# A change to a kernel

A Trainium2 kernel in Tile for eight cores. Each change is traced through the code before it is run; then its result is given, and at the end why.

## The inputs

From the reference program:

~~~python
kernel_name = 'mk_cond_seq_d2_seqx_r2_dd6e07'
~~~

The reference program's inputs, by name, type and shape, before any split over the cores:

~~~text
x: bfloat16 [8, 1024, 512]
cond_2048: bfloat16 [8, 1024]
mask_BxS_ff1: bfloat16 [8, 1024]
L0_cond_norm_w: bfloat16 [512]
L0_cond_norm_b: bfloat16 [512]
L0_cond_q_w: bfloat16 [512, 512]
L0_cond_q_b: bfloat16 [512]
L0_cond_k_w: bfloat16 [512, 512]
L0_cond_k_b: bfloat16 [512]
L0_cond_v_w: bfloat16 [512, 512]
L0_cond_v_b: bfloat16 [512]
L0_cond_emb_w: bfloat16 [1024, 1024]
L0_cond_emb_b: bfloat16 [1024]
L0_cond_sb_norm_w: bfloat16 [512]
L0_cond_sb_norm_b: bfloat16 [512]
L0_cond_out_w: bfloat16 [512, 512]
L0_cond_out_b: bfloat16 [512]
L1_cond_ln_g: bfloat16 [512]
L1_cond_ln_b: bfloat16 [512]
L1_cond_ada_w: bfloat16 [1536, 1024]
L1_cond_ada_b: bfloat16 [1536]
L1_cond_in_proj_w: bfloat16 [2048, 512]
L1_cond_conv_w: bfloat16 [1024, 4]
L1_cond_conv_b: bfloat16 [1024]
L1_cond_x_proj_w: bfloat16 [96, 1024]
L1_cond_dt_proj_w: bfloat16 [1024, 64]
L1_cond_dt_proj_b: bfloat16 [1024]
L1_cond_A_log: bfloat16 [1024, 16]
L1_cond_D_param: bfloat16 [1024]
L1_cond_out_proj_w: bfloat16 [512, 1024]
~~~

## The kernel

This version passes the check below. Parts that the changes do not touch are left out, as marked.

~~~python
import concourse.bass as bass
import concourse.tile as tile
from concourse import mybir
BF = mybir.dt.bfloat16
F32 = mybir.dt.float32
I32 = mybir.dt.int32
ALU = mybir.AluOpType
ACTF = mybir.ActivationFunctionType
AX = mybir.AxisListType
T = 1024
D = 512
H = 16
DI = 1024
N = 16
TB = 256
# ... lines 16 to 25 stand in the diff
        "x": (ax, None, None),
        "cond_2048": (ax, None),
        "mask_BxS_ff1": (ax, None),
    }
def kernel(tc, ins, outs):
    nc = tc.nc
    out_d = outs[0]
    V, S, G, PE, SY = nc.vector, nc.scalar, nc.gpsimd, nc.tensor, nc.sync
    from contextlib import ExitStack
    with ExitStack() as es:
        cp = es.enter_context(tc.sbuf_pool(name="const", bufs=1))
# ... lines 37 to 46 stand in the diff
        xs = su.tile([128, 8, D], BF, name="xs", bufs=1)
        x_r = ins["x"].rearrange("b (s p) d -> (b p) s d", p=128)
        for s in range(4):
            (SY if s % 2 == 0 else S).dma_start(out=xs[:, 2 * s:2 * s + 2, :], in_=x_r[:, 2 * s:2 * s + 2, :])
        vrow = su.tile([128, 2, 128], BF, name="vrow", bufs=1)
        V.memset(vrow[:].rearrange("p a c -> p (a c)"), 0.0)
        rows = {}
        def ld_rows(grp, items):
            r0 = 0
            for k, n in items:
                rows[k] = (grp, r0, n)
                if k in ("cond_2048", "mask_BxS_ff1"):
                    G.dma_start(out=vrow[r0:r0 + n, grp, :], in_=ins[k].rearrange("b (r c) -> (b r) c", c=128))
                elif k in ("L0_cond_q_b", "L0_cond_k_b"):
                    G.dma_start(out=vrow[r0:r0 + 5, grp, 0:96], in_=ins[k][0:480].rearrange("(r c) -> r c", c=96))
                    G.dma_start(out=vrow[r0 + 5:r0 + 6, grp, 0:32], in_=ins[k][480:512].rearrange("(r c) -> r c", c=32))
                else:
                    G.dma_start(out=vrow[r0:r0 + n, grp, :], in_=ins[k].rearrange("(r c) -> r c", c=128))
                r0 += n
            return r0
        NR0 = ld_rows(0, [("L0_cond_norm_w", 4), ("L0_cond_norm_b", 4), ("L0_cond_k_b", 6), ("L0_cond_q_b", 6),
                          ("mask_BxS_ff1", 8)])
        wk_ = su.tile([128, 4, D], BF, name="wk_", bufs=1)
        SY.dma_start(out=wk_[:], in_=ins["L0_cond_k_w"].rearrange("(k p) e -> p k e", p=128))
        wq_ = su.tile([128, 4, D], BF, name="wq_", bufs=1)
        S.dma_start(out=wq_[:], in_=ins["L0_cond_q_w"].rearrange("(k p) e -> p k e", p=128))
        mrow = su.tile([128, T], BF, name="mrow", bufs=1)
        S.dma_start(out=mrow[:], in_=ins["mask_BxS_ff1"].rearrange("b t -> (b t)").partition_broadcast(128))
        wv = su.tile([128, 4, D], BF, name="wv", bufs=1)
        SY.dma_start(out=wv[:], in_=ins["L0_cond_v_w"].rearrange("(k p) e -> p k e", p=128))
        ident = cp.tile([128, 128], BF, name="ident")
        V.memset(ident[:], 1.0)
        G.affine_select(out=ident[:], in_=ident[:], pattern=[[1, 128]], base=0, channel_multiplier=-1,
                        compare_op=ALU.is_equal, fill=0.0)
# ... lines 81 to 83 left out
        vbrow = su.tile([128, D], BF, name="vbrow", bufs=1)
        V.memset(vbrow[:], 0.0)
        SY.dma_start(out=vbrow[0:1, :], in_=ins["L0_cond_v_b"].rearrange("(o e) -> o e", o=1))
        NR1 = ld_rows(1, [("cond_2048", 8), ("L0_cond_sb_norm_w", 4), ("L0_cond_sb_norm_b", 4), ("L0_cond_emb_b", 8),
                          ("L1_cond_ln_g", 4), ("L1_cond_ln_b", 4), ("L1_cond_ada_b", 12), ("L1_cond_D_param", 8)])
        embw = su.tile([128, 8, DI], BF, name="embw", bufs=1)
        ew_r = ins["L0_cond_emb_w"].rearrange("(k p) e -> p k e", p=128)
        for c in range(2):
            SY.dma_start(out=embw[:, 4 * c:4 * c + 4, :], in_=ew_r[:, 4 * c:4 * c + 4, :])
        wo = cp.tile([128, 4, D], BF, name="wo")
        SY.dma_start(out=wo[:], in_=ins["L0_cond_out_w"].rearrange("(k p) e -> p k e", p=128))
        obrow = cp.tile([128, D], BF, name="obrow")
        V.memset(obrow[:], 0.0)
        SY.dma_start(out=obrow[0:1, :], in_=ins["L0_cond_out_b"].rearrange("(o e) -> o e", o=1))
        cbrow = cp.tile([128, DI], BF, name="cbrow")
        G.memset(cbrow[:], 0.0)
        SY.dma_start(out=cbrow[0:1, :], in_=ins["L1_cond_conv_b"].rearrange("(o e) -> o e", o=1))
        cw = cp.tile([128, 8, 4], BF, name="cw")
        SY.dma_start(out=cw[:], in_=ins["L1_cond_conv_w"].rearrange("(e p) k -> p e k", p=128))
        al = cp.tile([128, 8, N], BF, name="al")
        SY.dma_start(out=al[:], in_=ins["L1_cond_A_log"].rearrange("(e p) n -> p e n", p=128))
        cbc = su.tile([128, DI], BF, name="cbc", bufs=1)
        SY.dma_start(out=cbc[:], in_=ins["cond_2048"].rearrange("b t -> (b t)").partition_broadcast(128))
        def rstd_of(var_ap, n, name):
            v = at.tile([128, 8], F32, name=name + "_v", tag="rs_v")
            y = at.tile([128, 8], F32, name=name + "_y", tag="rs_y", bufs=4)
            t = at.tile([128, 8], F32, name=name + "_t", tag="rs_t")
            V.tensor_scalar(v[:, :n], var_ap, 1e-5, None, ALU.add)
            V.tensor_scalar(y[:, :n].bitcast(I32), v[:, :n].bitcast(I32), 1, None, ALU.arith_shift_right)
            V.tensor_scalar(y[:, :n].bitcast(I32), y[:, :n].bitcast(I32), -1.0, float(0x5F3759DF), ALU.mult, ALU.add)
            for _ in range(3):
                V.tensor_tensor(t[:, :n], y[:, :n], y[:, :n], ALU.mult)
                V.scalar_tensor_tensor(t[:, :n], t[:, :n], -0.5, v[:, :n], ALU.mult, ALU.mult)
                V.scalar_tensor_tensor(y[:, :n], t[:, :n], 1.5, y[:, :n], ALU.add, ALU.mult)
            return y
        st = su.tile([128, 8, 6], F32, name="st0", bufs=1)
        mv0 = su.tile([128, 8, 2], F32, name="mv0", bufs=1)
        xh = su.tile([128, 8, D], BF, name="xh", bufs=1)
        xT = su.tile([128, 4, T], BF, name="xT", bufs=1)
        for c in range(2):
            for s in range(4 * c, 4 * c + 4):
                V.bn_stats(st[:, s, :], xs[:, s, :])
                V.bn_aggr(mv0[:, s, :], st[:, s, :])
            rs0 = rstd_of(mv0[:, 4 * c:4 * c + 4, 1], 4, "ln0")
            for s in range(4 * c, 4 * c + 4):
                V.tensor_scalar(xh[:, s, :], xs[:, s, :], mv0[:, s, 0:1], rs0[:, s - 4 * c:s - 4 * c + 1],
                                ALU.subtract, ALU.mult)
# ... lines 131 to 140 left out
        for c in range(2):
            for k in range(4):
                pt = gen([128, 4, 128], BF, "xTp")
# ... lines 144 to 146 left out
                src = pt[:].rearrange("p s t -> p (s t)")
# ... lines 148 to 158 left out
        kT = cp.tile([98, 6, T], BF, name="kT")
        qT = cp.tile([96, 6, T], BF, name="qT")
        qz = cp.tile([98, H, TB], BF, name="qz")
# ... lines 162 to 169 left out
        cz = dr.tile([16, T], BF, name="cz", tag="cz", bufs=1)
        SY.dma_start(out=cz[:], in_=czs[:])
# ... lines 172 to 176 left out
        def qk_proj(t, half):
            m = 96 if t < 5 else 32
            for w, o, which in ((wk_, kT, 0), (wq_, qT, 1)):
                ps = gen([96, 512], F32, "qkp")
# ... lines 181 to 184 left out
                if which == 0:
                    S.activation(dst, ps[0:m, :], ACTF.Identity, bias=kb[0:m, t:t + 1])
                else:
                    V.tensor_scalar(dst, ps[0:m, :], qb[0:m, t:t + 1], None, ALU.add)
        va = cp.tile([128, 8, H, 33], BF, name="va")
        def v_proj(s):
            ps = gen([128, 512], F32, "vp")
            for k in range(4):
                PE.matmul(ps[:], xT[:, k, 128 * s:128 * s + 128], wv[:, k, :], start=(k == 0), stop=False)
            PE.matmul(ps[:], sel[:, 0:128], vbrow[:], start=False, stop=True)
            src = ps[:].rearrange("p (h c) -> p h c", c=32)
            if s % 2 == 0:
                V.tensor_scalar(va[:, s, :, 0:32], src, mv_[:, s:s + 1], None, ALU.mult)
            else:
                S.activation(va[:, s, :, 0:32], src, ACTF.Copy, scale=mv_[:, s:s + 1])
            G.tensor_copy(va[:, s, :, 32:33], mw[:, s:s + 1].unsqueeze(2).broadcast_to((128, H, 1)))
        sqp = gen([128, 2, 6, 8, 3], F32, "sqp")
        def norms(t):
            for w, o in ((0, qT), (1, kT)):
# ... lines 204 to 206 left out
                else:
                    S.activation(sq[:], o[0:96, t, :], ACTF.Square)
                for s in range(8):
                    PE.matmul(sqp[:, w, t, s, :], sq[:, 128 * s:128 * s + 128], blk3[:],
                              start=(t == 0 and w == 0 and s == 0), stop=True, skip_group_check=True)
# ... lines 212 to 220 left out
        mxp = gen([1, 2, 128], BF, "mxp")
        for w in range(2):
            PE.transpose(mxp[:, w, :], mx[:, w:w + 1], ident[:])
# ... lines 224 to 229 left out
        V.tensor_scalar(flagi[:], flag[:], -1.0, 1.0, ALU.mult, ALU.add)
# ... lines 231 to 238 left out
        def affine(name, wv_, bv_, sc, sh, half):
# ... lines 240 to 242 left out
            V.tensor_scalar(t1[:], sc, 1.0, None, ALU.add)
            V.tensor_tensor(a[:], wv_, t1[:], ALU.mult)
            V.tensor_tensor(b[:], bv_, t1[:], ALU.mult)
            V.tensor_tensor(b[:], b[:], sh, ALU.add)
# ... lines 247 to 249 left out
            return a, b
        cwf = cp.tile([128, 8, 4], F32, name="cwf")
        V.tensor_scalar(cwf[:], cw[:], 0.5, None, ALU.mult)
        cdg = cp.tile([128, 8, 4, 128], BF, name="cdg")
        ddg = cp.tile([128, 8, 128], BF, name="ddg")
        dpar = vec("L1_cond_D_param")
        for e in range(8):
            for k in range(4):
                G.tensor_scalar(cdg[:, e, k, :], ident[:], cwf[:, e, k:k + 1], 1.0, ALU.mult, ALU.mult)
            G.tensor_scalar(ddg[:, e, :], ident[:], dpar[:, e:e + 1], 1.0, ALU.mult, ALU.mult)
        nA = cp.tile([128, 8, N], F32, name="nA")
        S.activation(nA[:], al[:], ACTF.Exp)
        V.tensor_scalar(nA[:], nA[:], -1.0, None, ALU.mult)
        hl = cp.tile([128, 8, N], F32, name="hl")
        halo = cp.tile([128, 8, 3], BF, name="halo")
        G.memset(halo[:], 0.0)
        ybuf = {}
        nt_of = (6, 5, 5)
        def fill_q(t0):
# ... lines 269 to 306 stand in the diff
            V.tensor_scalar(mb[:], mrow[0:1, :], mmax[0:1, :], 1.0e6, ALU.subtract, ALU.mult)
            mbb = su.tile([1, T], BF, name="mbb", bufs=1)
            V.tensor_copy(mbb[:], mb[:])
            for t in range(6):
                SY.dma_start(out=kT[97:98, t, :], in_=mbb[:])
            V.memset(mw[:], 1.0)
            V.tensor_copy(mv_[:], vec("mask_BxS_ff1"))
            for s in range(8):
                v_proj(s)
            cm = su.tile([128, 8, 16], F32, name="cm", bufs=1)
            for i in range(NB):
                fill_q(i * TB)
                SY.dma_start(out=qz[96:97, :, :], in_=cz[:, i * TB:i * TB + TB].rearrange("(o h) t -> o h t", o=1))
                for s in range(NS):
                    for h in range(H):
                        m2 = su.tile([128, 2], F32, name="m2", tag="m2")
                        for half in range(2):
                            sp = gen([128, 512], F32, "smx")
                            PE.matmul(sp[:], qz[:, h, 128 * s:128 * s + 128], kT[:, h // 3, 512 * half:512 * half + 512],
                                      start=True, stop=True)
                            V.reduce_max(m2[:, half:half + 1], sp[:], AX.X)
                        V.tensor_tensor(cm[:, NS * i + s, h:h + 1], m2[:, 0:1], m2[:, 1:2], ALU.max)
            cmb = su.tile([128, 8, 16], BF, name="cmb", bufs=1)
            V.tensor_scalar(cmb[:], cm[:], -1.0, None, ALU.mult)
            for s in range(8):
                ct = gen([16, 128], BF, "ctp")
                PE.transpose(ct[:], cmb[:, s, :], ident[:])
                V.tensor_copy(czs[:, 128 * s:128 * s + 128], ct[:])
            SY.dma_start(out=cz[:], in_=czs[:])
        wip = cp.tile([128, 4, 2 * DI], BF, name="wip")
        wxp = cp.tile([128, 8, 96], BF, name="wxp")
        wdt = cp.tile([128, 8, 128], BF, name="wdt")
        wop = cp.tile([128, 8, D], BF, name="wop")
        adv = cp.tile([128, 12], F32, name="adv")
        ctb = su.tile([128, DI], BF, name="ctb", bufs=1)
        def p_cond():
            V.tensor_scalar(chalf[:], vec("cond_2048"), 0.5, None, ALU.mult)
            S.activation(cth[:], chalf[:], ACTF.Tanh)
            V.scalar_tensor_tensor(cb_[:], cth[:], 1.0, chalf[:], ALU.add, ALU.mult)
            S.activation(ctb[:], cbc[:], ACTF.Tanh, scale=0.5)
            V.scalar_tensor_tensor(ctb[:], ctb[:], 1.0, cbc[:], ALU.add, ALU.mult)
        def p_emb():
            eps_ = gen([128, 8], F32, "embps")
            for e in range(8):
                for k in range(8):
                    PE.matmul(eps_[:, e:e + 1], embw[:, k, 128 * e:128 * e + 128], cb_[:, k:k + 1],
                              start=(k == 0), stop=(k == 7))
            V.tensor_tensor(ev[:], eps_[:], vec("L0_cond_emb_b"), ALU.add)
            s0["ab"] = affine("s0", vec("L0_cond_sb_norm_w"), vec("L0_cond_sb_norm_b"), ev[:, 0:4], ev[:, 4:8], True)
        aws = {}
        def p_ada_ld(c):
            aw = su.tile([128, 2, DI], BF, name="aw", tag="aw", bufs=3)
            SY.dma_start(out=aw[:], in_=ins["L1_cond_ada_w"][256 * c:256 * c + 256, :].rearrange("(j p) c -> p j c", p=128))
            aws[c] = aw
        def p_ada(c, j):
            if j == 0:
                p_ada_ld(c)
            junk = su.tile([128, DI], BF, name="junk", bufs=1, tag="junk")
            e = 2 * c + j
            V.scalar_tensor_tensor(junk[:], aws[c][:, j, :], 0.5, ctb[:], ALU.mult, ALU.mult, accum_out=adv[:, e:e + 1])
            if e == 11:
                V.tensor_tensor(adv[:], adv[:], vec("L1_cond_ada_b"), ALU.add)
                s0["ab1"] = affine("s1", vec("L1_cond_ln_g"), vec("L1_cond_ln_b"), adv[:, 4:8], adv[:, 0:4], False)
        ipns = {}
        def p_wip(e):
            if e % 4 == 0:
                ipn = su.tile([128, 4, D], BF, name="ipn", tag="ipn", bufs=3)
                SY.dma_start(out=ipn[:], in_=ins["L1_cond_in_proj_w"][128 * e:128 * e + 512, :].rearrange(
                    "(j p) d -> p j d", p=128))
                ipns["t"] = ipn
            pt = gen([128, 4, 128], BF, "wtp")
            for k in range(4):
                PE.transpose(pt[:, k, :], ipns["t"][:, e % 4, 128 * k:128 * k + 128], ident[:])
            dst = wip[:, :, 128 * e:128 * e + 128]
            V.tensor_scalar(dst, pt[:], 1.0 if e < 8 else 0.5, None, ALU.mult)
        def p_small():
            nt = su.tile([96, DI], BF, name="xpn", bufs=1)
            SY.dma_start(out=nt[:], in_=ins["L1_cond_x_proj_w"][:, :])
            pt = gen([128, 8, 96], BF, "wtp2")
            for e in range(8):
                PE.transpose(pt[:, e, :], nt[:, 128 * e:128 * e + 128], ident[0:96, 0:96])
            V.tensor_copy(wxp[:], pt[:])
            nt = su.tile([128, 8, 128], BF, name="dtn", bufs=1)
            G.memset(nt[:].rearrange("p e r -> p (e r)"), 0.0)
            SY.dma_start(out=nt[:, :, 0:64], in_=ins["L1_cond_dt_proj_w"].rearrange("(e p) r -> p e r", p=128))
            SY.dma_start(out=nt[:, :, 96:97], in_=ins["L1_cond_dt_proj_b"].rearrange("(e p o) -> p e o", p=128, o=1))
            pt = gen([128, 8, 128], BF, "wtp3")
            for e in range(8):
                PE.transpose(pt[:, e, :], nt[:, e, :], ident[:])
            V.tensor_copy(wdt[:], pt[:])
            V.tensor_scalar(cbrow[:], cbrow[:], 0.5, None, ALU.mult)
        def p_wop(j):
            opn = su.tile([128, DI], BF, name="opn", tag="opn")
            SY.dma_start(out=opn[:], in_=ins["L1_cond_out_proj_w"][128 * j:128 * j + 128, :])
            V.tensor_scalar(opn[:], opn[:], adv[:, 8 + j:9 + j], None, ALU.mult)
            pt = gen([128, 8, 128], BF, "wtp4")
            for e in range(8):
                PE.transpose(pt[:, e, :], opn[:, 128 * e:128 * e + 128], ident[:])
            V.tensor_copy(wop[:, :, 128 * j:128 * j + 128], pt[:])
        prep = [p_cond, p_emb]
        prep += [lambda c=c, j=j: p_ada(c, j) for c in range(6) for j in range(2)]
# ... lines 408 to 418 stand in the diff
        s0a, s0b = s0["ab"]
        s1a, s1b = s0["ab1"]
# ... lines 421 to 618 stand in the diff
                mine = wk.tile([128, D], BF, name="mine", tag="mine")
# ... lines 620 to 628 stand in the diff
                        cc.remote_dma_broadcast_einops(every[:], mc, remote_sem=recv, repeat="R p f -> S p R f")
                        cc.wait_inc(recv, 16, acquire=[every[:]])
# ... lines 631 to 653 stand in the diff
~~~

## The check

Each version is built for the chip and then run in the instruction-level simulator with its race detector on. The run must end, and the outputs must be finite and agree with the reference within bounds. A version can fail by a data race, a semaphore race, a deadlock, NaN or inf, wrong values, a read of memory that it has not written, or a refusal by the build. The simulator fills memory that was never written with NaN and refuses most reads of bytes that still belong to an earlier tile. Tile gives a tile its slot at its first write; tiles of one tag take their slots in the order in which the code first writes them, while other ready work may be reordered; a deadlock over slots is found when the kernel is built.

## Change 1, to the kernel above

~~~diff
--- before.py
+++ after.py
@@ -16,10 +16,11 @@
 NB = T // TB
 NS = TB // 128
 NG = 4
-POOL_N = 16
 SAFE = 3600.0
-LEAD = 0.18
 BIG = 1.0e36
+DA_LEAD = 3
+CB = 5
+EV = 1
 def input_shard_spec():
     ax = ("core_a", "core_b", "hbm")
     return {
@@ -37,10 +38,14 @@
         at = es.enter_context(tc.sbuf_pool(name="attn", bufs=2))
         pS = es.enter_context(tc.tile_pool(name="pS", bufs=2, space=bass.MemoryType.PSUM))
         pB = es.enter_context(tc.tile_pool(name="pB", bufs=2, space=bass.MemoryType.PSUM))
-        pG = es.enter_context(tc.tile_pool(name="pG", bufs=4, space=bass.MemoryType.PSUM))
+        pY = es.enter_context(tc.tile_pool(name="pY", bufs=1, space=bass.MemoryType.PSUM))
+        pG = es.enter_context(tc.tile_pool(name="pG", bufs=2, space=bass.MemoryType.PSUM))
         dr = es.enter_context(tc.tile_pool(name="dram", bufs=2, space=bass.MemoryType.DRAM))
         def gen(shape, dt, name):
             return pG.tile(shape, dt, name=name, tag="gen")
+        def run(g):
+            for _ in g:
+                pass
         su_cm = tc.sbuf_pool(name="start", bufs=2)
         su = su_cm.__enter__()
         wk = su
@@ -269,38 +274,42 @@
             for a in range(3):
                 V.tensor_copy(qz[32 * a:32 * a + 32, a:a + 3 * nt_of[a] - 2:3, :],
                               qT[32 * a:32 * a + 32, 0:nt_of[a], t0:t0 + TB])
-        def attn_tasks(i, t0):
-            y = at.tile([128, NS, D], BF, name=f"y{i}", tag="y", bufs=2)
-            ybuf[i] = y
-            cur = {}
-            HG = 4
-            def prep():
-                fill_q(t0)
-                SY.dma_start(out=qz[96:97, :, :], in_=cz[:, t0:t0 + TB].rearrange("(o h) t -> o h t", o=1))
-            def unit(h, mg):
-                hh = h % HG
-                if hh == 0 and mg == 0:
-                    cur["ps"] = gen([128, NS, HG, 33], F32, "yps")
-                yp = cur["ps"]
-                sp = pS.tile([128, 2, TB], F32, name="sps", tag="S")
-                for g in range(2):
-                    m = 2 * mg + g
-                    PE.matmul(sp[:, g, :], kT[:, h // 3, 128 * m:128 * m + 128], qz[:, h, :], start=True, stop=True)
-                pe = at.tile([128, 2, TB], BF, name="pexp", tag="pexp", bufs=4)
-                S.activation(pe[:], sp[:], ACTF.Exp)
-                for g in range(2):
-                    m = 2 * mg + g
-                    for s in range(NS):
-                        PE.matmul(yp[:, s, hh, :], pe[:, g, 128 * s:128 * s + 128], va[:, m, h, :],
-                                  start=(hh == 0 and m == 0 and s == 0), stop=(m == 7), skip_group_check=True)
-                if hh == HG - 1 and mg == 3:
-                    h0 = h + 1 - HG
-                    rd = at.tile([128, NS, HG], F32, name="rden", tag="rden")
-                    V.reciprocal(rd[:], yp[:, :, :, 32])
-                    for s in range(NS):
-                        V.tensor_tensor(y[:, s, 32 * h0:32 * (h0 + HG)].rearrange("p (h c) -> p h c", c=32),
-                                        yp[:, s, :, 0:32], rd[:, s, :].unsqueeze(2).broadcast_to((128, HG, 32)), ALU.mult)
-            return [(0.5, prep)] + [(0.5, lambda h=h, mg=mg: unit(h, mg)) for h in range(H) for mg in range(4)]
+        HG = 7
+        def attn_prep(i):
+            ybuf[i] = at.tile([128, NS, D], BF, name=f"y{i}", tag="y", bufs=2)
+            fill_q(i * TB)
+            SY.dma_start(out=qz[96:97, :, :], in_=cz[:, i * TB:i * TB + TB].rearrange("(o h) t -> o h t", o=1))
+        cur = {}
+        def attn_unit(i, h, mg):
+            hh = h % HG
+            nh = min(HG, H - (h - hh))
+            sp = pS.tile([128, 2, TB], F32, name="sps", tag="S")
+            for g in range(2):
+                m = 2 * mg + g
+                PE.matmul(sp[:, g, :], kT[:, h // 3, 128 * m:128 * m + 128], qz[:, h, :], start=True, stop=True)
+            yield
+            pe = at.tile([128, 2, TB], BF, name="pexp", tag="pexp", bufs=4)
+            S.activation(pe[:], sp[:], ACTF.Exp)
+            yield
+            if hh == 0 and mg == 0:
+                cur["ps"] = pY.tile([128, NS, HG, 33], F32, name="yps", tag="yps")
+            yp = cur["ps"]
+            for g in range(2):
+                m = 2 * mg + g
+                for s in range(NS):
+                    PE.matmul(yp[:, s, hh, :], pe[:, g, 128 * s:128 * s + 128], va[:, m, h, :],
+                              start=(hh == 0 and m == 0 and s == 0), stop=(m == 7), skip_group_check=True)
+            if hh == nh - 1 and mg == 3:
+                h0 = h - hh
+                y = ybuf[i]
+                rd = at.tile([128, NS, HG], F32, name="rden", tag="rden")
+                V.reciprocal(rd[:, :, 0:nh], yp[:, :, 0:nh, 32])
+                for s in range(NS):
+                    V.tensor_tensor(y[:, s, 32 * h0:32 * (h0 + nh)].rearrange("p (h c) -> p h c", c=32),
+                                    yp[:, s, 0:nh, 0:32], rd[:, s, 0:nh].unsqueeze(2).broadcast_to((128, nh, 32)),
+                                    ALU.mult)
+        def attn_list(i):
+            return [(i, h, mg) for h in range(H) for mg in range(4)]
         fv = nc.values_load(flagi[0:1, 0:1], min_val=0, max_val=1)
         with tc.If(fv > 0):
             mb = su.tile([1, T], F32, name="mb", bufs=1)
@@ -408,11 +417,13 @@
         prep += [lambda e=e: p_wip(e) for e in range(16)]
         prep += [p_small]
         prep += [lambda j=j: p_wop(j) for j in range(4)]
-        a0t = attn_tasks(0, 0)
+        attn_prep(0)
+        units = attn_list(0)
         done = 0
-        for k, (_, f) in enumerate(a0t):
-            f()
-            want = len(prep) * (k + 1) // len(a0t)
+        for k, a in enumerate(units):
+            for _ in attn_unit(*a):
+                pass
+            want = len(prep) * (k + 1) // len(units)
             while done < want:
                 prep[done]()
                 done += 1
@@ -421,198 +432,266 @@
         B = {}
         su_cm.__exit__(None, None, None)
         wk = es.enter_context(tc.sbuf_pool(name="late", bufs=2, reuse_waits="tile"))
-        def front_tasks(i, t0):
-            q = {}
-            def layer_norm(src, name):
-                stt = wk.tile([128, NS, 6], F32, name="st", tag="st")
-                mv = wk.tile([128, NS, 2], F32, name="mv", tag="mv")
-                for s in range(NS):
-                    V.bn_stats(stt[:, s, :], src[:, s, :])
-                    V.bn_aggr(mv[:, s, :], stt[:, s, :])
-                rs = rstd_of(mv[:, :, 1], NS, name)
-                yn = wk.tile([128, NS, D], BF, name="yn", tag="yn", bufs=1)
-                for s in range(NS):
-                    V.tensor_scalar(yn[:, s, :], src[:, s, :], mv[:, s, 0:1], rs[:, s:s + 1], ALU.subtract, ALU.mult)
-                return yn
-            def l0a():
-                q["yn"] = layer_norm(ybuf[i], "lnb")
-                q["hT"] = wk.tile([128, 4, TB], BF, name="hT", tag="hT")
-                x1 = wk.tile([128, NS, D], BF, name="x1", tag="x1")
-                SY.dma_start(out=x1[:], in_=x_r[:, NS * i:NS * i + NS, :])
-                B[i] = dict(x1=x1, u={}, z={})
+        def layer_norm(src, name):
+            stt = wk.tile([128, NS, 6], F32, name="st", tag="st")
+            mv = wk.tile([128, NS, 2], F32, name="mv", tag="mv")
+            for s in range(NS):
+                V.bn_stats(stt[:, s, :], src[:, s, :])
+                V.bn_aggr(mv[:, s, :], stt[:, s, :])
+            rs = rstd_of(mv[:, :, 1], NS, name)
+            yn = wk.tile([128, NS, D], BF, name="yn", tag="yn", bufs=1)
+            for s in range(NS):
+                V.tensor_scalar(yn[:, s, :], src[:, s, :], mv[:, s, 0:1], rs[:, s:s + 1], ALU.subtract, ALU.mult)
+            return yn
+        def together(gens):
+            live = list(gens)
+            while live:
+                for g in list(live):
+                    try:
+                        next(g)
+                    except StopIteration:
+                        live.remove(g)
+                if live:
+                    yield
+        def staggered(gens, gap):
+            todo, live, n = list(gens), [], 0
+            while todo or live:
+                for g in list(live):
+                    try:
+                        next(g)
+                    except StopIteration:
+                        live.remove(g)
+                if todo and n % gap == 0:
+                    g = todo.pop(0)
+                    try:
+                        next(g)
+                        live.append(g)
+                    except StopIteration:
+                        pass
+                n += 1
+                if todo or live:
+                    yield
+        def tr4(src, k, name):
+            pt = gen([128, NS, 128], BF, name)
+            for s in range(NS):
+                PE.transpose(pt[:, s, :], src[:, s, 128 * k:128 * k + 128], ident[:])
+            return pt[:].rearrange("p s t -> p (s t)")
+        def front(i):
+            b = B[i] = dict(u={}, z={})
+            x1 = b["x1"] = wk.tile([128, NS, D], BF, name="x1", tag="x1", bufs=3)
+            SY.dma_start(out=x1[:], in_=x_r[:, NS * i:NS * i + NS, :])
+            yn = layer_norm(ybuf[i], "lnb")
+            hT = wk.tile([128, 4, TB], BF, name="hT", tag="hT")
+            yield
             def l0t(k):
-                pt = gen([128, NS, 128], BF, "ynp")
-                for s in range(NS):
-                    PE.transpose(pt[:, s, :], q["yn"][:, s, 128 * k:128 * k + 128], ident[:])
+                ptf = tr4(yn, k, "ynp")
+                yield
                 xh_ = wk.tile([128, TB], BF, name="xh_", tag="xh_")
                 th = wk.tile([128, TB], BF, name="th", tag="th")
-                ptf = pt[:].rearrange("p s t -> p (s t)")
                 S.activation(th[:], ptf, ACTF.Tanh, bias=s0b[:, k:k + 1], scale=s0a[:, k:k + 1])
                 V.tensor_scalar(xh_[:], ptf, s0a[:, k:k + 1], s0b[:, k:k + 1], ALU.mult, ALU.add)
-                V.scalar_tensor_tensor(q["hT"][:, k, :], th[:], 1.0, xh_[:], ALU.add, ALU.mult)
+                yield
+                V.scalar_tensor_tensor(hT[:, k, :], th[:], 1.0, xh_[:], ALU.add, ALU.mult)
+            yield from staggered([l0t(k) for k in range(4)], 1)
+            yield
             def l0b(s):
-                x1 = B[i]["x1"]
                 ps = gen([128, D], F32, "ops")
                 for k in range(4):
-                    PE.matmul(ps[:], q["hT"][:, k, 128 * s:128 * s + 128], wo[:, k, :], start=(k == 0), stop=False)
+                    PE.matmul(ps[:], hT[:, k, 128 * s:128 * s + 128], wo[:, k, :], start=(k == 0), stop=False)
                 PE.matmul(ps[:], sel[:, 0:128], obrow[:], start=False, stop=True)
+                yield
                 V.tensor_tensor(x1[:, s, :], ps[:], x1[:, s, :], ALU.add)
-            def l1a():
-                q["xn"] = layer_norm(B[i]["x1"], "lnc")
-                q["xnT"] = wk.tile([128, 4, TB], BF, name="xnT", tag="hT")
+            yield from staggered([l0b(s) for s in range(NS)], 1)
+            xn = layer_norm(x1, "lnc")
+            xnT = wk.tile([128, 4, TB], BF, name="xnT", tag="hT")
+            yield
             def l1t(k):
-                pt = gen([128, NS, 128], BF, "xnp")
-                for s in range(NS):
-                    PE.transpose(pt[:, s, :], q["xn"][:, s, 128 * k:128 * k + 128], ident[:])
-                S.activation(q["xnT"][:, k, :], pt[:].rearrange("p s t -> p (s t)"), ACTF.Identity,
-                             bias=s1b[:, k:k + 1], scale=s1a[:, k:k + 1])
-            def inx(e0):
-                u = B[i]["u"]
-                xin = wk.tile([128, 2, TB + 3], BF, name="xin", tag="xin")
-                ps = gen([128, 2, TB], F32, "ips")
+                ptf = tr4(xn, k, "xnp")
+                yield
+                S.activation(xnT[:, k, :], ptf, ACTF.Identity, bias=s1b[:, k:k + 1], scale=s1a[:, k:k + 1])
+            yield from staggered([l1t(k) for k in range(4)], 1)
+            yield
+            def inproj(ps, e0):
                 for g in range(2):
                     e = e0 + g
                     for k in range(4):
-                        PE.matmul(ps[:, g, :], wip[:, k, 128 * e:128 * e + 128], q["xnT"][:, k, :],
+                        PE.matmul(ps[:, g, :], wip[:, k, 128 * e:128 * e + 128], xnT[:, k, :],
                                   start=(k == 0), stop=(k == 3))
+            def inx(e0):
+                xin = wk.tile([128, 2, TB + 3], BF, name="xin", tag="xin")
+                ps = gen([128, 2, TB], F32, "ips")
+                inproj(ps, e0)
                 G.tensor_copy(xin[:, :, 0:3], halo[:, e0:e0 + 2, :])
+                yield
                 S.copy(xin[:, :, 3:TB + 3], ps[:])
-                G.tensor_copy(halo[:, e0:e0 + 2, :], xin[:, :, TB:TB + 3])
+                yield
+                if i + 1 < NB:
+                    G.tensor_copy(halo[:, e0:e0 + 2, :], xin[:, :, TB:TB + 3])
                 pc = gen([128, 2, TB], F32, "cps")
                 for g in range(2):
                     e = e0 + g
                     for k in range(4):
                         PE.matmul(pc[:, g, :], cdg[:, e, k, :], xin[:, g, k:k + TB], start=(k == 0), stop=False)
                     PE.matmul(pc[:, g, :], cbrow[:, 128 * e:128 * e + 128], sel[:], start=False, stop=True)
+                yield
                 th = wk.tile([128, 2, TB], BF, name="thu", tag="thu")
                 S.activation(th[:], pc[:], ACTF.Tanh)
+                yield
                 ut = wk.tile([128, 2, TB], BF, name="u", tag="u", bufs=6)
                 V.scalar_tensor_tensor(ut[:], th[:], 1.0, pc[:], ALU.add, ALU.mult)
                 for g in range(2):
-                    u[e0 + g] = ut[:, g, :]
+                    b["u"][e0 + g] = ut[:, g, :]
+            yield from staggered([inx(e) for e in range(0, 8, 2)], 3)
+            yield
+            ps = gen([96, TB], F32, "xdp")
+            for e in range(8):
+                PE.matmul(ps[:], wxp[:, e, :], b["u"][e], start=(e == 0), stop=(e == 7))
+            xd = wk.tile([128, TB], BF, name="xd", tag="xd")
+            G.memset(xd[96:128, :], 1.0)
+            yield
+            V.tensor_copy(xd[0:96, :], ps[:])
+            cd = dr.tile([16, TB], BF, name="cd", tag="cd", bufs=4)
+            SY.dma_start(out=cd[:], in_=xd[80:96, :])
+            yield
+            b["C"] = []
+            for g in range(N // NG):
+                Cb = wk.tile([128, NG, TB], BF, name="Cb", tag="Cb", bufs=CB)
+                SY.dma_start(out=Cb[:].rearrange("p n t -> p (n t)"),
+                             in_=cd[NG * g:NG * g + NG, :].rearrange("n t -> (n t)").partition_broadcast(128))
+                b["C"].append(Cb)
+            def bdiag():
+                bp = gen([128, NS, 128], BF, "btp")
+                for s in range(NS):
+                    PE.transpose(bp[:, s, :], xd[:, 128 * s:128 * s + 128], ident[:])
+                yield
+                Bt = wk.tile([128, NS, 16], BF, name="Bt", tag="Bt")
+                V.tensor_copy(Bt[:], bp[:, :, 64:80])
+                yield
+                b["dB"] = {}
+                for g in range(N // NG):
+                    for s in range(NS):
+                        dB = wk.tile([128, NG, 128], BF, name="dB", tag="dB", bufs=8 * NS)
+                        G.affine_select(out=dB[:], in_=Bt[:, s, NG * g:NG * g + NG].unsqueeze(2).broadcast_to((128, NG, 128)),
+                                        pattern=[[0, NG], [1, 128]], base=0, channel_multiplier=-1,
+                                        compare_op=ALU.is_equal, fill=0.0)
+                        b["dB"][g, s] = dB
+                        yield
+            def dtchain():
+                zr = wk.tile([128, 8, TB], BF, name="zr", tag="zr", bufs=1)
+                def dtp(e0):
+                    ps = gen([128, 2, TB], F32, "dtp")
+                    for g in range(2):
+                        PE.matmul(ps[:, g, :], wdt[:, e0 + g, :], xd[:], start=True, stop=True)
+                    yield
+                    S.copy(zr[:, e0:e0 + 2, :], ps[:])
+                yield from staggered([dtp(e) for e in range(0, 8, 2)], 1)
+                yield
+                dt_ = b["dt"] = wk.tile([128, 8, TB], BF, name="dt_", tag="dt_")
+                zf = zr[:].rearrange("p e t -> p (e t)")
+                df = dt_[:].rearrange("p e t -> p (e t)")
+                V.tensor_scalar(df, zf, 40.0, None, ALU.min)
+                yield
+                S.activation(df, df, ACTF.Exp)
+                yield
+                S.activation(df, df, ACTF.Ln, bias=1.0)
+                yield
+                yield
+                V.tensor_tensor(df, df, zf, ALU.max)
+                yield
+                du = wk.tile([128, 8, TB], BF, name="du", tag="zr", bufs=1)
+                if i > 0:
+                    a0 = b["a0"] = wk.tile([128, 8, N], F32, name="a0", tag="a0")
+                    G.tensor_tensor(a0[:], nA[:], dt_[:, :, 0:1].broadcast_to((128, 8, N)), ALU.mult)
+                for e in range(8):
+                    G.tensor_tensor(du[:, e, :], dt_[:, e, :], b["u"][e], ALU.mult)
+                    if e % 2 == 1:
+                        yield
+                    if e == 1 and i > 0:
+                        S.activation(a0[:], a0[:], ACTF.Exp)
+                G.memset(dt_[:, :, 0:1], BIG)
+                yield
+                b["dT"] = wk.tile([128, NS, DI], BF, name="dT", tag="dT")
+                def dtt(s):
+                    pt = gen([128, 8, 128], BF, "dup")
+                    for e in range(8):
+                        PE.transpose(pt[:, e, :], du[:, e, 128 * s:128 * s + 128], ident[:])
+                    yield
+                    V.tensor_copy(b["dT"][:, s, :], pt[:].rearrange("p e t -> p (e t)"))
+                yield from staggered([dtt(s) for s in range(NS)], 1)
             def inz(e0):
                 ps = gen([128, 2, TB], F32, "zps")
-                for g in range(2):
-                    e = 8 + e0 + g
-                    for k in range(4):
-                        PE.matmul(ps[:, g, :], wip[:, k, 128 * e:128 * e + 128], q["xnT"][:, k, :],
-                                  start=(k == 0), stop=(k == 3))
+                inproj(ps, 8 + e0)
+                yield
                 th = wk.tile([128, 2, TB], BF, name="thz", tag="thu")
                 S.activation(th[:], ps[:], ACTF.Tanh)
+                yield
                 zt = wk.tile([128, 2, TB], BF, name="z", tag="z", bufs=6)
                 V.scalar_tensor_tensor(zt[:], th[:], 1.0, ps[:], ALU.add, ALU.mult)
                 for g in range(2):
-                    B[i]["z"][e0 + g] = zt[:, g, :]
-            def xdbl():
-                u = B[i]["u"]
-                ps = gen([96, TB], F32, "xdp")
-                for e in range(8):
-                    PE.matmul(ps[:], wxp[:, e, :], u[e], start=(e == 0), stop=(e == 7))
-                xd = wk.tile([128, TB], BF, name="xd", tag="xd")
-                G.memset(xd[96:128, :], 1.0)
-                V.tensor_copy(xd[0:96, :], ps[:])
-                q["xd"] = xd
-                cd = dr.tile([16, TB], BF, name="cd", tag="cd")
-                SY.dma_start(out=cd[:], in_=xd[80:96, :])
-                B[i]["C"] = []
-                for g in range(N // NG):
-                    Cb = wk.tile([128, NG, TB], BF, name="Cb", tag="Cb", bufs=5)
-                    SY.dma_start(out=Cb[:].rearrange("p n t -> p (n t)"),
-                                 in_=cd[NG * g:NG * g + NG, :].rearrange("n t -> (n t)").partition_broadcast(128))
-                    B[i]["C"].append(Cb)
-                bp = gen([128, NS, 128], BF, "btp")
-                for s in range(NS):
-                    PE.transpose(bp[:, s, :], xd[:, 128 * s:128 * s + 128], ident[:])
-                Bt = wk.tile([128, NS, 16], BF, name="Bt", tag="Bt")
-                V.tensor_copy(Bt[:], bp[:, :, 64:80])
-                B[i]["dB"] = {}
-                for g in range(N // NG):
-                    for s in range(NS):
-                        dB = wk.tile([128, NG, 128], BF, name="dB", tag="dB", bufs=4 * NS + 3)
-                        G.affine_select(out=dB[:], in_=Bt[:, s, NG * g:NG * g + NG].unsqueeze(2).broadcast_to((128, NG, 128)),
-                                        pattern=[[0, NG], [1, 128]], base=0, channel_multiplier=-1,
-                                        compare_op=ALU.is_equal, fill=0.0)
-                        B[i]["dB"][g, s] = dB
-            def dtp(e0):
-                if e0 == 0:
-                    q["zr"] = wk.tile([128, 8, TB], BF, name="zr", tag="zr", bufs=1)
-                ps = gen([128, 2, TB], F32, "dtp")
-                for g in range(2):
-                    PE.matmul(ps[:, g, :], wdt[:, e0 + g, :], q["xd"][:], start=True, stop=True)
-                S.copy(q["zr"][:, e0:e0 + 2, :], ps[:])
-            def dtf():
-                dt_ = wk.tile([128, 8, TB], BF, name="dt_", tag="dt_")
-                zf = q["zr"][:].rearrange("p e t -> p (e t)")
-                df = dt_[:].rearrange("p e t -> p (e t)")
-                V.tensor_scalar(df, zf, 40.0, None, ALU.min)
-                S.activation(df, df, ACTF.Exp)
-                S.activation(df, df, ACTF.Ln, bias=1.0)
-                V.tensor_tensor(df, df, zf, ALU.max)
-                B[i]["dt"] = dt_
-                q["du"] = wk.tile([128, 8, TB], BF, name="du", tag="zr", bufs=1)
-                for e in range(8):
-                    G.tensor_tensor(q["du"][:, e, :], dt_[:, e, :], B[i]["u"][e], ALU.mult)
-                if i > 0:
-                    a0 = wk.tile([128, 8, N], F32, name="a0", tag="a0")
-                    G.tensor_tensor(a0[:], nA[:], dt_[:, :, 0:1].broadcast_to((128, 8, N)), ALU.mult)
-                    S.activation(a0[:], a0[:], ACTF.Exp)
-                    B[i]["a0"] = a0
-                G.memset(dt_[:, :, 0:1], BIG)
-            def dtt(s):
-                if s == 0:
-                    B[i]["dT"] = wk.tile([128, NS, DI], BF, name="dT", tag="dT")
-                pt = gen([128, 8, 128], BF, "dup")
-                for e in range(8):
-                    PE.transpose(pt[:, e, :], q["du"][:, e, 128 * s:128 * s + 128], ident[:])
-                V.tensor_copy(B[i]["dT"][:, s, :], pt[:].rearrange("p e t -> p (e t)"))
-            ts = [(2.0, l0a)] + [(0.6, lambda k=k: l0t(k)) for k in range(4)] + [(1.2, lambda s=s: l0b(s)) for s in range(NS)]
-            ts += [(2.0, l1a)] + [(0.5, lambda k=k: l1t(k)) for k in range(4)]
-            ts += [(2.0, lambda e=e: inx(e)) for e in range(0, 8, 2)]
-            ts += [(3.0, xdbl)] + [(0.7, lambda e=e: dtp(e)) for e in range(0, 8, 2)] + [(5.0, dtf)]
-            ts += [(1.0, lambda s=s: dtt(s)) for s in range(NS)]
-            ts += [(1.2, lambda e=e: inz(e)) for e in range(0, 8, 2)]
-            return ts
-        def scan(i, j, g):
-            b = B[i]
+                    b["z"][e0 + g] = zt[:, g, :]
+            def zchain():
+                for _ in range(4):
+                    yield
+                yield from staggered([inz(e) for e in range(0, 8, 2)], 3)
+            yield from together([dtchain(), bdiag(), zchain()])
+        NP = 64
+        def where(p):
+            i, r = divmod(p, NP)
+            j, r = divmod(r, 8)
+            return i, j, r // 2, 2 * (r % 2)
+        st_ = {}
+        def sc_c(i, j):
+            if i > 0:
+                c = st_["c", i, j] = wk.tile([128, N], BF, name="c", tag="c", bufs=3)
+                G.tensor_tensor(c[:], B[i]["a0"][:, j, :], hl[:, j, :], ALU.mult)
+        def sc_dA(p):
+            i, j, g, n0 = where(p)
+            dA = st_["dA", p] = wk.tile([128, 2, TB], F32, name="dA", tag="dA", bufs=DA_LEAD + 1)
+            for n in range(2):
+                nn = NG * g + n0 + n
+                S.activation(dA[:, n, :], B[i]["dt"][:, j, :], ACTF.Exp, scale=nA[:, j, nn:nn + 1])
+        def sc_b(p):
+            i, j, g, n0 = where(p)
+            bp = st_["b", p] = pB.tile([128, 2, TB], F32, name="bps", tag="b")
+            for s in range(NS):
+                for n in range(2):
+                    PE.matmul(bp[:, n, 128 * s:128 * s + 128], B[i]["dT"][:, s, 128 * j:128 * j + 128],
+                              B[i]["dB"][g, s][:, n0 + n, :], start=(s == 0 and n == 0), stop=(i == 0),
+                              skip_group_check=True)
+            if i > 0:
+                nn = NG * g + n0
+                PE.matmul(bp[:, :, 0], ident[:], st_["c", i, j][:, nn:nn + 2], start=False, stop=True,
+                          skip_group_check=True)
+        def sc_scan(p):
+            i, j, g, n0 = where(p)
+            if n0 == 0:
+                st_["h", i, j, g] = wk.tile([128, NG, TB], BF, name="h", tag="h", bufs=5)
+            h = st_["h", i, j, g]
+            V.tensor_tensor_scan(h[:, n0:n0 + 2, :].rearrange("p n t -> p (n t)"),
+                                 st_.pop(("dA", p))[:].rearrange("p n t -> p (n t)"),
+                                 st_.pop(("b", p))[:].rearrange("p n t -> p (n t)"), 0.0, ALU.mult, ALU.add)
+            if n0 == 2:
+                lo = NG * g
+                if i + 1 < NB:
+                    G.tensor_copy(hl[:, j, lo:lo + NG].unsqueeze(2), h[:, :, TB - 1:TB])
+                G.tensor_tensor(h[:], h[:], B[i]["C"][g][:], ALU.mult)
+        def sc_y(p):
+            i, j, g, n0 = where(p)
+            if n0 != 2:
+                return
             if g == 0:
-                b["yp"] = gen([128, TB], F32, "ysum")
-                PE.matmul(b["yp"][:], ddg[:, j, :], b["u"][j], start=True, stop=False)
-                if i > 0:
-                    b["c"] = wk.tile([128, N], BF, name="c", tag="c", bufs=3)
-                    G.tensor_tensor(b["c"][:], b["a0"][:, j, :], hl[:, j, :], ALU.mult)
-            yp = b["yp"]
-            h = wk.tile([128, NG, TB], BF, name="h", tag="h", bufs=5)
-            for n0 in range(0, NG, 2):
-                nn = NG * g + n0
-                dA = wk.tile([128, 2, TB], F32, name="dA", tag="dA", bufs=4)
-                for n in range(2):
-                    S.activation(dA[:, n, :], b["dt"][:, j, :], ACTF.Exp, scale=nA[:, j, nn + n:nn + n + 1])
-                bp = pB.tile([128, 2, TB], F32, name="bps", tag="b")
-                for s in range(NS):
-                    for n in range(2):
-                        PE.matmul(bp[:, n, 128 * s:128 * s + 128], b["dT"][:, s, 128 * j:128 * j + 128],
-                                  b["dB"][g, s][:, n0 + n, :], start=(s == 0 and n == 0), stop=(i == 0),
-                                  skip_group_check=True)
-                if i > 0:
-                    PE.matmul(bp[:, :, 0], ident[:], b["c"][:, nn:nn + 2], start=False, stop=True,
-                              skip_group_check=True)
-                V.tensor_tensor_scan(h[:, n0:n0 + 2, :].rearrange("p n t -> p (n t)"),
-                                     dA[:].rearrange("p n t -> p (n t)"), bp[:].rearrange("p n t -> p (n t)"),
-                                     0.0, ALU.mult, ALU.add)
-            lo = NG * g
-            if i + 1 < NB:
-                G.tensor_copy(hl[:, j, lo:lo + NG].unsqueeze(2), h[:, :, TB - 1:TB])
-            kp = max(0, min(NG, POOL_N - lo))
-            if kp > 0:
-                G.tensor_tensor(h[:, 0:kp, :], h[:, 0:kp, :], b["C"][g][:, 0:kp, :], ALU.mult)
-            if kp < NG:
-                V.tensor_tensor(h[:, kp:NG, :], h[:, kp:NG, :], b["C"][g][:, kp:NG, :], ALU.mult)
+                st_["y"] = pY.tile([128, TB], F32, name="ysum", tag="ysum")
+                PE.matmul(st_["y"][:], ddg[:, j, :], B[i]["u"][j], start=True, stop=False)
+            h = st_.pop(("h", i, j, g))
             for n in range(NG):
-                PE.matmul(yp[:], ident[:], h[:, n, :], start=False, stop=(lo + n == N - 1))
-            if g == N // NG - 1:
-                if j == 0:
-                    b["yz"] = wk.tile([128, 8, TB], BF, name="yz", tag="yz", bufs=1)
-                V.tensor_tensor(b["yz"][:, j, :], yp[:], b["z"][j], ALU.mult)
+                PE.matmul(st_["y"][:], ident[:], h[:, n, :], start=False, stop=(NG * g + n == N - 1))
+        def sc_yz(p):
+            i, j, g, n0 = where(p)
+            if n0 != 2 or g != N // NG - 1:
+                return
+            if j == 0:
+                B[i]["yz"] = wk.tile([128, 8, TB], BF, name="yz", tag="yz", bufs=1)
+            V.tensor_tensor(B[i]["yz"][:, j, :], st_["y"][:], B[i]["z"][j], ALU.mult)
         def outp(i):
             b = B[i]
             for s in range(NS):
@@ -620,9 +699,12 @@
                 ps = gen([128, D], F32, "fps")
                 for e in range(8):
                     PE.matmul(ps[:], b["yz"][:, e, 128 * s:128 * s + 128], wop[:, e, :], start=(e == 0), stop=(e == 7))
+                yield
                 V.tensor_tensor(mine[:], ps[:], b["x1"][:, s, :], ALU.add)
+                yield
+                yield
                 for c in range(2):
-                    every = wk.tile([128, 8, 256], BF, name="every", tag="every", bufs=1)
+                    every = wk.tile([128, 8, 256], BF, name="every", tag="every", bufs=EV)
                     mc = mine[:, 256 * c:256 * c + 256]
                     with tc.collective(replica_groups=[list(range(8))], shared_outs=[every[:]], sems=1) as cc:
                         (recv,) = cc.sems
@@ -631,23 +713,68 @@
                     t0 = TB * i + 128 * s
                     o = out_d[:, t0:t0 + 128, 256 * c:256 * c + 256].rearrange("r p d -> p r d")
                     SY.dma_start(out=o, in_=every[:])
-        for _, f in front_tasks(0, 0):
-            f()
-        bg = []
-        for i in range(1, NB):
-            ts = attn_tasks(i, i * TB) + front_tasks(i, i * TB)
-            tot = sum(c for c, _ in ts)
-            acc = 0.0
-            for c, f in ts:
-                bg.append((i - 1 - LEAD + acc / tot, f))
-                acc += c
-        pos = 0
-        steps = 8 * (N // NG)
-        for i in range(NB):
-            for k in range(steps):
-                now = i + k / steps
-                while pos < len(bg) and bg[pos][0] <= now:
-                    bg[pos][1]()
-                    pos += 1
-                scan(i, k // (N // NG), k % (N // NG))
-            outp(i)
+                    for _ in range(8 if i + 1 < NB else 0):
+                        yield
+        def chain(*gens):
+            for g in gens:
+                yield from g
+                yield
+        def attn_run(i, start, rate):
+            attn_prep(i)
+            yield
+            todo, live, acc = attn_list(i), [], 0.0
+            while todo or live:
+                for g in list(live):
+                    try:
+                        next(g)
+                    except StopIteration:
+                        live.remove(g)
+                acc += rate
+                while todo and acc >= 1.0:
+                    acc -= 1.0
+                    g = attn_unit(*todo.pop(0))
+                    next(g)
+                    live.append(g)
+                yield
+        def idle(n):
+            for _ in range(n):
+                yield
+        ET = mybir.EngineType
+        with tc.manual_schedule(engines={ET.PE, ET.Activation, ET.DVE, ET.Pool, ET.SP}):
+            run(together([front(0), attn_run(1, 0, 1.3)]))
+            bgs = []
+            def advance():
+                for g in list(bgs):
+                    try:
+                        next(g)
+                    except StopIteration:
+                        bgs.remove(g)
+            total = NB * NP
+            for p in range(DA_LEAD):
+                sc_dA(p)
+            sc_b(0)
+            for p in range(total + 6):
+                i, r = divmod(p, NP)
+                if r == 0 and p < total:
+                    if i > 0:
+                        bgs.append(chain(idle(6), outp(i - 1)))
+                    if i + 1 < NB:
+                        bgs.append(front(i + 1))
+                    if i + 2 < NB:
+                        bgs.append(attn_run(i + 2, 0, 1.1))
+                if (p + 4) % 8 == 0 and p + 4 < total:
+                    sc_c((p + 4) // NP, (p + 4) % NP // 8)
+                if p + DA_LEAD < total:
+                    sc_dA(p + DA_LEAD)
+                if p + 1 < total:
+                    sc_b(p + 1)
+                if p < total:
+                    sc_scan(p)
+                if p - 3 >= 0 and p - 3 < total:
+                    sc_y(p - 3)
+                if p - 4 >= 0 and p - 4 < total:
+                    sc_yz(p - 4)
+                advance()
+            while bgs:
+                advance()
+            run(outp(NB - 1))
~~~

### Trace

1. The hunks, in order.
   - Constants: `POOL_N` and `LEAD` go; `DA_LEAD = 3`, `CB = 5`, `EV = 1` come.
   - PSUM pools: `pY` (bufs 1) is added and `pG` drops from 4 to 2; `run` is added.
   - Attention: `HG` goes from 4 to 7, `yps` moves to `pY`, and units become three-stage generators.
   - Start phase: `attn_prep(0)`, then units drained one at a time between the `prep` calls.
   - Late phase: `front(i)` is a generator; `x1` has bufs 3, `cd` 4, `dB` 16, `Cb` 5, `yz` 1, `u` and `z` 6. `scan` is split into `sc_c`, `sc_dA`, `sc_b`, `sc_scan`, `sc_y`, `sc_yz`.
   - `outp` becomes a generator with yields between its parts; `every` has bufs `EV`.
   - Driver: one loop over `p` inside `tc.manual_schedule` naming PE, Activation, DVE, Pool and SP.

2. PSUM space. `pS` 2, `pB` 2, `pY` with tags `yps` and `ysum` at one each, and `pG` 2 make 8 banks. `yps` is 2·7·33·4 = 1848 bytes, under the 2048 that the Trainium skill gives for a bank. Eight banks are exactly the memory.

3. Is the `HG = 7` grouping right? The groups start at h = 0, 7, 14, with `nh` = 7, 7, 2. The only `start` is at hh = 0, m = 0, s = 0. By the Trainium skill that clears the bits of the whole bank, so the first write of each other column region overwrites and later ones add. The last group reads only `0:nh`, which is written. The next `yps` is first written in a later unit's third stage, after the previous group's reciprocal and products. Closed.

4. Scan pipeline slots. At trip p, `sc_dA(p + 3)` precedes `sc_scan(p)`, so dA p..p+3 are live: four slots, `bufs=DA_LEAD + 1`. `sc_b(p + 1)` before `sc_scan(p)` keeps two `bps` in two slots. `h` of group k is written at 2k and 2k+1 and read by `sc_y` at 2k+4, so three of five are live. `ysum` of j is begun at p = 8j+4 and read at 8j+11; that of j+1 begins at 8j+12. All fit in code order.

5. Does `front(i+1)` finish before tile i+1 needs it? Counting its `next` calls: 1 for the norm; 2–7 for `l0t`; 8–10 for `l0b` and the second norm; 11–15 for `l1t`; 16–29 for `inx` (starts at rounds 0, 3, 6, 9, finishing at round 13); 30–31 for `xdp` and `cd`; 32 for `Cb` and the start of `together`. In `dtchain`, `dtp` ends at 36, Ln is at 39, max at 41, the `a0` Exp at 43, `G.memset(dt_[:, :, 0:1], BIG)` at 46 and `dtt` ends at 49. `sc_c` for the next tile comes after 60 calls, so names and values are ready.

6. The `gen` tag with two slots. In `inx`, `pc` (rounds 2–4) overlaps the next `ips` (round 3): two live. In `together`, `dtp` and `btp` make two, and later `zps` and `dup` make two. `fps` of `outp` at call 8 meets only `ops`, and at call 27 only the last `cps`. No third live tile is found.

7. `u` and `z`. The eighth `u` tile is written at call 29, p = 28 for i = 0; it needs tile 1 of tile 0, last read by `sc_y(25)` at p = 28, which precedes `advance()`. It fits exactly. The fourth `z` of tile 1 is written at p = 46, and its slot's last read is at p = 35.

8. `Cb` with five slots. `front(1)` writes four `Cb` at call 32, p = 31. Tile 0 holds four, read for every j by `G.tensor_tensor(h[:], h[:], B[i]["C"][g][:], ALU.mult)`. The second new one must wait for tile 0's group 0 at j = 7, p = 57. Only the SP queue waits there. For tile 1, the SP stores behind it are those of `outp`: the `every` store at call 30 lies before call 32, and the one at call 38 is merely late. With order kept per engine, Pool reaches p = 57 without SP, so no cycle is shown here. It closes only on that reading of the order; were the walk one global order, it too would stall.

9. `yz` with one slot. Its first write per tile is in `sc_yz` under `if j == 0: B[i]["yz"] = wk.tile(..., tag="yz", bufs=1)`, with g = 3 and n0 = 2, so q = 64i + 7 and trip p = q + 4 = 64i + 11. For i = 1 that is p = 75. When does the last reader of tile 0's `yz` come?

10. That reader is `outp(0)`, appended at p = 64 as `chain(idle(6), outp(i - 1))`. Call k of it falls at p = 63 + k. Calls 1–6 are `idle`, call 7 is the `yield` in `chain`, and call 8 (p = 71) does the s = 0 matmuls on `yz`. Call 9 is the add and call 10 the extra yield. Call 11 does c = 0 and begins the eight yields of `for _ in range(8 if i + 1 < NB else 0)`, which stand inside the c loop; here outp's i is 0 and NB is 4, so eight apply. Call 19 does c = 1. The s = 1 matmuls, which read `b["yz"][:, e, 128:256]`, come at call 27, p = 90.

11. So the DVE write of the new `yz` at p = 75 needs the only slot, still owned by tile 0 until the PE matmuls of p = 90. Can PE reach them first? Before them PE has `sc_b(p + 1)` for p from 75 on. `pB` has two slots, freed only by DVE scans. DVE's `sc_scan(75)` precedes the stuck `sc_yz(71)` in trip 75, but `sc_scan(76)` follows it. `sc_b(77)` at p = 76 takes the slot of scan 75 and can go; `sc_b(78)` at p = 77 needs scan 76, which sits behind the stuck write. PE stops at p = 77 and never gets to p = 90.

12. Could reordering rescue it? The s = 1 matmuls need only `yz`, `wop` and a `gen` slot, so a free scheduler might move them earlier. But the loop stands inside `manual_schedule(engines={ET.PE, ET.Activation, ET.DVE, ET.Pool, ET.SP})`, which names both PE and DVE and fixes their order as written. Nothing else releases the slot: the tile's readers include s = 1. The cycle is DVE write of `yz` → PE matmuls at p = 90 → `sc_b(78)` → scan 76 → DVE write.

13. `every` with bufs 1: the next collective waits for the previous SP store, issued earlier. The last `outp(NB - 1)` runs after the loop. Neither adds a cycle.

14. Weighing. Numbers and ordering elsewhere hold on the counts made, and the Cb wait is survivable if order is per engine. The single `yz` slot against an `outp` whose reads of it are spread over 20 trips is a certain cycle in the written order, met when the slots are assigned at build. The forecast is a deadlock.

Verdict before the run: it deadlocks (chance of passing: 6 in 100).

### Result

The version deadlocked.

~~~text
concourse.bass_interp.DeadlockException: Deadlock detected!
Tile yz_5934 (needed by I-5935, InstTensorTensor from kernel.py::694) is waiting for a slot of tag 'yz' (without tag= or offset=, a tile's tag is its name) of pool 'late' (bufs=1); all of that tag's slots are held by yz_4101.
Tile ysum_5964 (needed by I-5965, InstMatmult from kernel.py::684) is waiting for a slot of tag 'ysum' (without tag= or offset=, a tile's tag is its name) of pool 'pY' (bufs=1); all of that tag's slots are held by ysum_5695.
Tile dA_5987 (needed by I-5988, InstActivation from kernel.py::652) is waiting for a slot of tag 'dA' (without tag= or offset=, a tile's tag is its name) of pool 'late' (bufs=4); all of that tag's slots are held by dA_5838, dA_5885, dA_5922, dA_5953.
If the tiles on a line above must be live at the same time, raise bufs= for their tag or give some of them another tag.
Core 0, ins I-5963, InstTensorScalarPtr from kernel.py::670 deadlocked waiting for instruction I-5935, InstTensorTensor from kernel.py::694 to start in instruction I-5963
Core 0, ins I-5966, InstMatmult from kernel.py::687 deadlocked waiting for instruction I-5965, InstMatmult from kernel.py::684 to start in instruction I-5966
Core 0, ins I-5967, InstMatmult from kernel.py::687 deadlocked waiting for instruction I-5966, InstMatmult from kernel.py::687 to start in instruction I-5967
Core 0, ins I-5968, InstMatmult from kernel.py::687 deadlocked waiting for instruction I-5967, InstMatmult from kernel.py::687 to start in instruction I-5968
Core 0, ins I-5972, InstMatmult from kernel.py::477 deadlocked waiting for instruction I-5969, InstMatmult from kernel.py::687 to start in instruction I-5972
Core 0, ins I-5973, InstMatmult from kernel.py::477 deadlocked waiting for instruction I-5972, InstMatmult from kernel.py::477 to start in instruction I-5973
[cut]
~~~

## Trying a fix

Steps 9 to 12 found it: yz_5934, first written by I-5935 at line 694, waits for yz_4101, whose second-half matmuls stand at p = 90. The ysum and dA lines follow from it. The repair is to place both halves' reads before p = 75, without more SBUF.

~~~diff
--- before.py
+++ after.py
@@ -696,5 +696,5 @@
             b = B[i]
             for s in range(NS):
-                mine = wk.tile([128, D], BF, name="mine", tag="mine")
+                mine = b["mine", s] = wk.tile([128, D], BF, name="mine", tag="mine")
                 ps = gen([128, D], F32, "fps")
                 for e in range(8):
@@ -702,6 +702,8 @@
                 yield
                 V.tensor_tensor(mine[:], ps[:], b["x1"][:, s, :], ALU.add)
-                yield
-                yield
+            yield
+            yield
+            for s in range(NS):
+                mine = b["mine", s]
                 for c in range(2):
                     every = wk.tile([128, 8, 256], BF, name="every", tag="every", bufs=EV)
~~~

Both matmul groups now stand at calls 8 and 9, p = 71 and 72, before the write at p = 75. Two `mine` tiles fit the pool's two slots, and `fps` and `ops` alternate over two `gen` slots. Collectives move to calls 12, 20, 28 and 36, so the third store still precedes the `Cb` loads at call 32. The main risk is a second fault in the later tiles or in the collectives, hidden so far. Chance of passing: 73 in 100.

The patched version passed the check.

The run confirms that moving the second half's matmuls ahead of the first half's collectives removes the deadlock; the patched version was not run on a chip. The patch cures the fault with one `yz` slot and no more SBUF. It gives up the second half's matmuls between the first half's sends and the rest, and holds both `mine` tiles longer. The two hunks work only together. The printed code shows no further place to mend.

## Why change 1 failed

The deciding rule comes from the code and the message: a slot is freed only after its tile's last use, here a read, and `manual_schedule` keeps the written order inside its region on each engine that it lists, here all five. A last read written, on its own engine, behind work that waits, directly or through other engines, for the first write of the next tile in that slot can then never come.

The old driver had the same `yz` with `bufs=1`, but it called all of `outp(i)` before the next tile's scans.

On a chip. The build stops while the instructions are being ordered, so no program exists and nothing reaches a chip.

The trace in hindsight. The forecast was right; steps 9 and 10 decided it (p = 75 against p = 90, both recounted).

Step 11 is false: "PE stops at p = 77". `sc_y(73)` (j = 1, g = 0, n0 = 2) needs the single `ysum` slot at p = 76, so PE stops there, as I-5966 waiting on I-5965 shows. Step 12's link "`sc_b(78)` → scan 76" is a real dependency, but PE never gets as far as `sc_b(78)`; the `ysum` wait stops it first, and step 4 had the numbers for that.

Step 12's reading that `manual_schedule` fixes the written order was a guess about the builder, which the printed waits support. The doubt over `Cb` in step 8 is settled by the patched version, which keeps those lines and passed. Step 13's finding that `every` adds no cycle has the same support.

To carry over. When a task is split into generators under a fixed engine order, compute for each tag the trip of the first write that reuses a slot and the trip of the last read of the tile that held it, counting every yield in between. Where that read is written later, ask whether the read itself, or work that its engine must first pass, waits, directly or through other engines, for that write; only then is it a deadlock. Do it for all readers, since here only the s = 1 matmuls came too late.
